# A change to a kernel

A Trainium2 kernel in Tile for eight cores. Each change is traced through the code before it is run; then its result is given, and at the end why.

## The inputs

From the reference program:

~~~python
kernel_name = 'mk_adaln_d1_jaxref_r8_ad3f20'
_drawn_inputs = setup_float32
def setup_float32(seed: int=0):
    np.random.seed(seed)
    _w = jnp.asarray
    def _L0_attn_setup():
        import jax, jax.numpy as jnp
        import numpy as np
        NUM_HEADS = 16
        LN_EPS = 1e-05
        key = jax.random.key(0)
        ks = jax.random.split(key, 5)
        B, S, E = (4, 128, 128)
        x = jax.random.normal(ks[0], (B, S, E), dtype=jnp.float32)
        Wq = jax.random.normal(ks[1], (E, E), dtype=jnp.float32) * E ** (-0.5)
        Wk = jax.random.normal(ks[2], (E, E), dtype=jnp.float32) * E ** (-0.5)
        Wv = jax.random.normal(ks[3], (E, E), dtype=jnp.float32) * E ** (-0.5)
        Wo = jax.random.normal(ks[4], (E, E), dtype=jnp.float32) * E ** (-0.5)
        gamma = jnp.ones((E,), dtype=jnp.float32)
        beta = jnp.zeros((E,), dtype=jnp.float32)
        return {'x': x, 'Wq': Wq, 'Wk': Wk, 'Wv': Wv, 'Wo': Wo, 'gamma': gamma, 'beta': beta}
    _L0_attn_in = _L0_attn_setup()
    def _L0_ffn_setup():
        import jax, jax.numpy as jnp
        import numpy as np
        E, K = (8, 2)
        key = jax.random.key(0)
        ks = jax.random.split(key, 5)
        B, S, H, I = (2, 128, 128, 512)
        scale_h = 1.0 / np.sqrt(H)
        scale_i = 1.0 / np.sqrt(I)
        return {'hidden_states': jax.random.normal(ks[0], (B, S, H), jnp.float32), 'conf_w': jax.random.normal(ks[1], (E, H), jnp.float32) * 0.1 * scale_h, 'conf_b': jnp.zeros((E,), jnp.float32), 'gate_w': jax.random.normal(ks[2], (E, I, H), jnp.float32) * scale_h, 'up_w': jax.random.normal(ks[3], (E, I, H), jnp.float32) * scale_h, 'down_w': jax.random.normal(ks[4], (E, H, I), jnp.float32) * scale_i, 'wealth': jnp.ones((E,), jnp.float32)}
    _L0_ffn_in = _L0_ffn_setup()
    _L0_c = _w((lambda *s: np.random.randn(*s).astype(np.float32) * 0.05)(8, 128))
    _L0_wmod = _w((lambda *s: np.random.randn(*s).astype(np.float32) * 0.05)(128, 6 * 128) * 128 ** (-0.5))
    _d = {'L0_attn_x': _L0_attn_in['x'], 'L0_attn_Wq': _L0_attn_in['Wq'], 'L0_attn_Wk': _L0_attn_in['Wk'], 'L0_attn_Wv': _L0_attn_in['Wv'], 'L0_attn_Wo': _L0_attn_in['Wo'], 'L0_attn_gamma': _L0_attn_in['gamma'], 'L0_attn_beta': _L0_attn_in['beta'], 'L0_ffn_conf_w': _L0_ffn_in['conf_w'], 'L0_ffn_conf_b': _L0_ffn_in['conf_b'], 'L0_ffn_gate_w': _L0_ffn_in['gate_w'], 'L0_ffn_up_w': _L0_ffn_in['up_w'], 'L0_ffn_down_w': _L0_ffn_in['down_w'], 'L0_ffn_wealth': _L0_ffn_in['wealth'], 'L0_c': _L0_c, 'L0_wmod': _L0_wmod}
    _x0 = _d['L0_attn_x']
    _d['L0_attn_x'] = jax.random.normal(jax.random.fold_in(jax.random.key(0), 1), (8, 512, 128), dtype=_x0.dtype)
    del _x0
    return _d
def setup_float32(seed=0):
    import zlib
    import numpy as np
    out = dict(_drawn_inputs(seed))
    spreads = {'L0_attn_gamma': (1.0, 0.2),
     'L0_attn_beta': (0.0, 0.33),
     'L0_ffn_conf_b': (0.0, 0.1),
     'L0_ffn_wealth': (1.0, 0.2)}
    factors = {}
    for name, (base, spread) in spreads.items():
        noise = np.random.default_rng([zlib.crc32(name.encode()), seed]).standard_normal(out[name].shape)
        drawn = base * np.exp(spread * noise) if base else spread * noise
        out[name] = jnp.asarray(drawn.astype(out[name].dtype))
    for name, factor in factors.items():
        out[name] = (out[name] * factor).astype(out[name].dtype)
    return out
def setup_inputs():
    return {k: jnp.asarray(v).astype(jnp.bfloat16) for k, v in setup_float32(0).items()}
~~~

## The kernel

This version passes the check below.

~~~python
import concourse.bass as bass
import concourse.tile as tile
from concourse import mybir
F32 = mybir.dt.float32
BF = mybir.dt.bfloat16
AF = mybir.ActivationFunctionType
OP = mybir.AluOpType
AX = mybir.AxisListType
CORES = ("core_a", "core_b", "hbm")
GROUP = [list(range(8))]
EPS = 1e-5
SCALE = 8 ** -0.5
LOW = -3.0e38
SHIFT = 44.0
LIMIT = 8.0 * (112.0 / SCALE) ** 4
def input_shard_spec():
    return {
        "L0_attn_x": (CORES, None, None),
        "L0_c": (CORES, None),
        "L0_ffn_gate_w": (CORES, None, None),
        "L0_ffn_up_w": (CORES, None, None),
        "L0_ffn_down_w": (CORES, None, None),
    }
def kernel(tc, ins, outs):
    nc = tc.nc
    V, S, T, G = nc.vector, nc.scalar, nc.tensor, nc.gpsimd
    out = outs[0]
    x_d = ins["L0_attn_x"]
    with tc.sbuf_pool(name="cst", bufs=1) as cst, tc.sbuf_pool(name="wk", bufs=3) as wk, \
            tc.psum_pool(name="sc", bufs=2) as scp, tc.psum_pool(name="one", bufs=1) as onep:
        def t(shape, dt, name):
            return cst.tile(shape, dt, name=name)
        def load(shape, name, src, eng=nc.sync):
            tl = t(shape, BF, name)
            eng.dma_start(out=tl[:], in_=src)
            return tl
        x_b = t([128, 4, 128], BF, "x_b")
        xv = x_d[0].rearrange("(t p) e -> p t e", p=128)
        wmod = t([128, 768], BF, "wmod")
        nc.sync.dma_start(out=x_b[:, 0], in_=xv[:, 0])
        c_col = load([128, 1], "c_col", ins["L0_c"][:, :].rearrange("o p -> p o"), nc.scalar)
        S.preload_act_table_set("exp_and_others")
        nc.sync.dma_start(out=wmod[:, 0:256], in_=ins["L0_wmod"][:, 0:256])
        nc.sync.dma_start(out=x_b[:, 1:4], in_=xv[:, 1:4])
        raw = {n: load([128, 128], "raw" + n, ins["L0_attn_" + n][:, :]) for n in ("Wq", "Wk", "Wv")}
        nc.sync.dma_start(out=wmod[:, 256:768], in_=ins["L0_wmod"][:, 256:768])
        raw["Wo"] = load([128, 128], "rawWo", ins["L0_attn_Wo"][:, :])
        gam = load([128, 1], "gam", ins["L0_attn_gamma"][:].unsqueeze(1))
        bet = load([128, 1], "bet", ins["L0_attn_beta"][:].unsqueeze(1))
        cw = load([8, 128], "cw", ins["L0_ffn_conf_w"][:, :])
        gw = load([128, 4, 128], "gw", ins["L0_ffn_gate_w"][0].rearrange("(p c) h -> p c h", c=4))
        uw = load([128, 4, 128], "uw", ins["L0_ffn_up_w"][0].rearrange("(p c) h -> p c h", c=4))
        dw = load([128, 128, 4], "dw", ins["L0_ffn_down_w"][0].rearrange("h (p c) -> h p c", c=4))
        cb_row = load([1, 8], "cb_row", ins["L0_ffn_conf_b"][:].unsqueeze(0))
        wl = load([128, 8], "wl", ins["L0_ffn_wealth"][:].unsqueeze(0).broadcast_to([128, 8]))
        hT = t([128, 512], BF, "hT")
        WT = {n: t([128, 128], BF, n + "T") for n in ("Wq", "Wk", "Wv", "Wo", "Wg", "Wc")}
        QT = t([128, 4, 512], BF, "QT")
        KT = t([128, 4, 512], BF, "KT")
        mine = t([128, 1536], BF, "mine")
        every = t([128, 8, 1536], BF, "every")
        bw = t([128, 128], F32, "bw")
        xb = t([128, 4, 128], F32, "xb")
        x1 = t([128, 4, 128], F32, "x1")
        h2T = t([128, 512], BF, "h2T")
        hcT = t([128, 8, 512], BF, "hcT")
        cmb = t([128, 4, 8], BF, "cmb")
        cwT = t([128, 8], BF, "cwT")
        wlh = t([128, 8], F32, "wlh")
        gbb = t([128, 128], F32, "gbb")
        mod = t([128, 6], F32, "mod")
        ca1 = t([128, 1], F32, "ca1")
        cb1 = t([128, 1], F32, "cb1")
        ga = t([128, 1], F32, "ga")
        sb = t([128, 1], F32, "sb")
        sil = t([128, 1], BF, "sil")
        sg = t([128, 1], F32, "sg")
        ident = t([128, 128], BF, "ident")
        mhalf = t([128, 4], F32, "mhalf")
        m16 = t([128, 16], F32, "m16")
        hm = t([128, 4], F32, "hm")
        hb = t([128, 128], BF, "hb")
        peak = t([128, 8], F32, "peak")
        prod = t([128, 4], BF, "prod")
        scl = t([128, 4], F32, "scl")
        shift = t([128, 1], F32, "shift")
        mj = t([128, 4], F32, "mj")
        Vp = t([128, 4, 16, 9], BF, "Vp")
        ones1 = t([1, 128], BF, "ones1")
        top = t([128, 8], F32, "top")
        cent = t([128, 128], BF, "cent")
        caus = t([128, 128], BF, "caus")
        rs1 = t([128, 4], F32, "rs1")
        mv1 = t([128, 4, 2], F32, "mv1")
        st1 = t([128, 4, 6], F32, "st1")
        obank = onep.tile([128, 2, 256], F32, name="O")
        def rstd(rs, var, n):
            G.tensor_scalar(out=rs, in0=var, scalar1=EPS, scalar2=None, op0=OP.add)
            G.tensor_tensor(out=rs, in0=rs, in1=mhalf[:, 0:n], op=OP.pow)
        z1 = t([128, 4, 128], BF, "z1")
        def norm1(eng, b):
            eng.tensor_scalar(out=z1[:, b], in0=x_b[:, b], scalar1=mv1[:, b, 0:1], scalar2=rs1[:, b:b + 1],
                              op0=OP.subtract, op1=OP.mult)
        def select(tile_, op, fill, base, pattern, cm):
            G.affine_select(out=tile_, in_=tile_, compare_op=op, fill=fill, base=base, pattern=pattern, channel_multiplier=cm)
        def clampgate(dst, src, n, nm):
            hi = t([128, n], F32, "ch" + nm)
            lo = t([128, n], F32, "cl" + nm)
            pos = t([128, n], F32, "cp" + nm)
            G.tensor_scalar(out=hi[:], in0=src, scalar1=0.5, scalar2=0.25, op0=OP.mult, op1=OP.max)
            G.tensor_scalar(out=lo[:], in0=src, scalar1=0.5, scalar2=-0.25, op0=OP.mult, op1=OP.min)
            G.tensor_scalar(out=pos[:], in0=src, scalar1=0.0, scalar2=None, op0=OP.is_ge)
            G.tensor_tensor(out=hi[:], in0=hi[:], in1=lo[:], op=OP.subtract)
            G.tensor_tensor(out=hi[:], in0=hi[:], in1=pos[:], op=OP.mult)
            G.tensor_tensor(out=dst, in0=hi[:], in1=lo[:], op=OP.add)
        def tok(b):
            return slice(b * 128, (b + 1) * 128)
        def bound(b, sq, bank):
            nps = onep.tile([128, 2, 128], F32, name=bank)
            T.matmul(out=nps[:].rearrange("p a q -> p (a q)"), lhsT=hb[:], rhs=sq[:].rearrange("p a q -> p (a q)"),
                     start=True, stop=True)
            cur, old = peak[:, 2 * b:2 * b + 2], peak[:, 2 * max(b - 1, 0):2 * max(b - 1, 0) + 2]
            V.tensor_reduce(out=cur, in_=nps[:], axis=AX.X, op=OP.max)
            V.scalar_tensor_tensor(out=cur, in0=cur, scalar=1e8, in1=old, op0=OP.min, op1=OP.max if b else OP.min)
            V.tensor_tensor(out=prod[:, b:b + 1], in0=cur[:, 0:1], in1=cur[:, 1:2], op=OP.mult)
            yield
            tps = onep.tile([128, 1], F32, name=bank)
            T.matmul(out=tps[:], lhsT=prod[:, b:b + 1].broadcast_to([128, 128]), rhs=prod[:, b:b + 1], start=True, stop=True)
            V.tensor_scalar(out=scl[:, b:b + 1], in0=tps[:], scalar1=LIMIT, scalar2=SCALE, op0=OP.is_le, op1=OP.mult)
        def qkv(b, tr, banks, split=False):
            sl = tok(b)
            zps = onep.tile([128, 128], BF, name=tr)
            T.transpose(out=zps[:], in_=z1[:, b], identity=ident[:])
            V.tensor_scalar(out=hT[:, sl], in0=zps[:], scalar1=ca1[:], scalar2=mod[:, 0:1], op0=OP.mult, op1=OP.add)
            yield
            if len(banks) == 3:
                kp, qp, vp = (onep.tile([128, 128], F32, name=n)[:] for n in banks)
            elif split:
                kp = onep.tile([128, 128], F32, name=banks[0])[:]
                ps = onep.tile([128, 2, 128], F32, name=banks[1])
                qp, vp = ps[:, 0], ps[:, 1]
            else:
                ps = onep.tile([128, 3, 128], F32, name=banks[0])
                kp, qp, vp = (ps[:, i] for i in range(3))
            T.matmul(out=qp, lhsT=WT["Wq"][:], rhs=hT[:, sl], start=True, stop=True)
            T.matmul(out=kp, lhsT=WT["Wk"][:], rhs=hT[:, sl], start=True, stop=True)
            T.matmul(out=vp, lhsT=hT[:, sl], rhs=WT["Wv"][:], start=True, stop=True)
            V.tensor_tensor(out=QT[:, :, sl], in0=qp.unsqueeze(1).broadcast_to([128, 4, 128]),
                            in1=hm[:].unsqueeze(2).broadcast_to([128, 4, 128]), op=OP.mult)
            if b == 0 or split:
                if split:
                    yield
                for j in range(4):
                    S.copy(out=KT[32 * j:32 * j + 32, j, sl], in_=kp[32 * j:32 * j + 32])
            else:
                V.tensor_tensor(out=KT[:, :, sl], in0=kp.unsqueeze(1).broadcast_to([128, 4, 128]),
                                in1=mj[:].unsqueeze(2).broadcast_to([128, 4, 128]), op=OP.mult)
            if b == 0:
                yield
            V.tensor_copy(out=Vp[:, b, :, 0:8], in_=vp.rearrange("p (d h) -> p h d", h=16))
            sq = wk.tile([128, 2, 128], BF, name="sq", bufs=2)
            if b < 2:
                S.activation(out=sq[:, 1], in_=kp, func=AF.Square)
                S.activation(out=sq[:, 0], in_=qp, func=AF.Square)
            else:
                yield
                S.activation(out=sq[:], in_=ps[:, 0:2], func=AF.Square)
            yield
            yield from bound(b, sq, ("m1", "m0", "w", "w")[b])
        recs = t([128, 4, 16], F32, "recs")
        def soft(qb):
            O = obank[:, qb % 2, 0:144].rearrange("p (h d) -> p h d", d=9)
            rec = recs[:, qb]
            V.tensor_scalar(out=rec, in0=O[:, :, 8], scalar1=1e-36, scalar2=None, op0=OP.max)
            V.reciprocal(out=rec, in_=rec)
            a = wk.tile([128, 16, 8], BF, name="a", bufs=4)
            V.tensor_tensor(out=a[:], in0=O[:, :, 0:8], in1=rec.unsqueeze(2).broadcast_to([128, 16, 8]), op=OP.mult)
            return a
        def chain(qb, a):
            sl = tok(qb)
            ms = "m1" if qb % 2 else "m0"
            af = a[:].rearrange("p h d -> p (h d)")
            yield
            zp2 = onep.tile([128, 128], BF, name=ms)
            T.transpose(out=zp2[:], in_=af, identity=ident[:])
            st2 = wk.tile([128, 6], F32, name="st2")
            V.bn_stats(out=st2[:], in_=af)
            mv2 = wk.tile([128, 2], F32, name="mv2")
            V.bn_aggr(out=mv2[:], in_=st2[:])
            rs2 = wk.tile([128, 1], F32, name="rs2")
            rstd(rs2[:], mv2[:, 1:2], 1)
            lnT = wk.tile([128, 128], BF, name="lnT")
            V.tensor_copy(out=lnT[:], in_=zp2[:])
            yield
            ops = onep.tile([128, 128], F32, name=ms)
            T.matmul(out=ops[:], lhsT=lnT[:], rhs=WT["Wc"][:], start=True, stop=True)
            yield
            V.scalar_tensor_tensor(out=x1[:, qb], in0=ops[:], scalar=rs2[:], in1=xb[:, qb], op0=OP.mult, op1=OP.add)
            st3 = wk.tile([128, 6], F32, name="st3")
            V.bn_stats(out=st3[:], in_=x1[:, qb])
            mv3 = wk.tile([128, 2], F32, name="mv3")
            V.bn_aggr(out=mv3[:], in_=st3[:])
            rs3 = wk.tile([128, 1], F32, name="rs3")
            rstd(rs3[:], mv3[:, 1:2], 1)
            yield
            yield
            z3 = wk.tile([128, 128], BF, name="z3")
            V.tensor_scalar(out=z3[:], in0=x1[:, qb], scalar1=mv3[:, 0:1], scalar2=rs3[:], op0=OP.subtract, op1=OP.mult)
            yield
            zp3 = onep.tile([128, 128], BF, name=ms)
            T.transpose(out=zp3[:], in_=z3[:], identity=ident[:])
            V.tensor_scalar(out=h2T[:, sl], in0=zp3[:], scalar1=cb1[:], scalar2=sb[:], op0=OP.mult, op1=OP.add)
            yield
            lps = onep.tile([128, 8], F32, name=ms)
            T.matmul(out=lps[:], lhsT=h2T[:, sl], rhs=cwT[:], start=True, stop=False)
            T.matmul(out=lps[:], lhsT=ones1[:], rhs=cb_row[:], start=False, stop=True)
            yield
            th = wk.tile([128, 8], F32, name="th")
            S.activation(out=th[:], in_=lps[:], func=AF.Tanh, scale=0.5)
            bid = wk.tile([128, 8], F32, name="bid")
            V.scalar_tensor_tensor(out=bid[:], in0=th[:], scalar=1.0, in1=wlh[:], op0=OP.add, op1=OP.mult)
            m8 = wk.tile([128, 8], F32, name="m8")
            V.max(out=m8[:], in_=bid[:])
            mid = wk.tile([128, 1], F32, name="mid")
            V.tensor_scalar(out=mid[:], in0=m8[:, 0:1], scalar1=m8[:, 1:2], scalar2=-0.5, op0=OP.add, op1=OP.mult)
            V.tensor_copy(out=top[:, 0:2], in_=m8[:, 0:2])
            rep = wk.tile([128, 8], F32, name="rep")
            V.match_replace(out=rep[:], in_to_replace=top[:], in_values=bid[:], imm_value=LOW)
            yield
            tw = wk.tile([128, 8], F32, name="tw")
            S.activation(out=tw[:], in_=bid[:], func=AF.Tanh, bias=mid[:])
            V.tensor_scalar(out=rep[:], in0=rep[:], scalar1=LOW / 2, scalar2=0.5, op0=OP.is_le, op1=OP.mult)
            V.scalar_tensor_tensor(out=cmb[:, qb], in0=tw[:], scalar=1.0, in1=rep[:], op0=OP.add, op1=OP.mult)
            yield
            for q in range(2):
                bps = onep.tile([128, 4, 128], F32, name=ms)
                for e in range(4):
                    T.matmul(out=bps[:, e], lhsT=cmb[:, qb, 4 * q + e:4 * q + e + 1].broadcast_to([128, 128]), rhs=ident[:],
                             start=True, stop=True)
                V.tensor_tensor(out=hcT[:, 4 * q:4 * q + 4, sl], in0=bps[:], in1=h2T[:, sl].unsqueeze(1).broadcast_to([128, 4, 128]),
                                op=OP.mult)
                yield
        def expert_weights():
            for i, src in enumerate((lambda c: gw[:, c, :], lambda c: uw[:, c, :], lambda c: dw[:, :, c])):
                ps = onep.tile([128, 512], BF, name="w")
                for c in range(4):
                    T.transpose(out=ps[:, c * 128:(c + 1) * 128], in_=src(c), identity=ident[:])
                V.tensor_copy(out=mine[:, i * 512:(i + 1) * 512], in_=ps[:])
                yield
            with tc.collective(replica_groups=GROUP, shared_outs=[every[:]], sems=1) as cc:
                (recv,) = cc.sems
                cc.remote_dma_broadcast_einops(every[:], mine[:], remote_sem=recv, repeat="R p f -> S p R f")
                cc.wait_inc(recv, 16, acquire=[every[:]])
        def out_gates():
            mps = onep.tile([128, 4], F32, name="m1")
            for k in range(4):
                T.matmul(out=mps[:, k:k + 1], lhsT=wmod[:, (k + 2) * 128:(k + 3) * 128], rhs=sil[:], start=True, stop=True)
            V.tensor_copy(out=mod[:, 2:6], in_=mps[:])
            clampgate(ga[:], mod[:, 2:3], 1, "a")
            G.tensor_scalar(out=cb1[:], in0=mod[:, 4:5], scalar1=0.5, scalar2=1.0, op0=OP.mult, op1=OP.add)
            G.tensor_scalar(out=sb[:], in0=mod[:, 3:4], scalar1=0.5, scalar2=None, op0=OP.mult)
        def out_weights():
            V.tensor_scalar(out=raw["Wo"][:], in0=raw["Wo"][:], scalar1=ga[:], scalar2=None, op0=OP.mult)
            G.tensor_scalar(out=wlh[:], in0=wl[:], scalar1=0.5, scalar2=None, op0=OP.mult)
            yield
            ps = onep.tile([128, 2, 128], BF, name="m1")
            T.transpose(out=ps[:, 0], in_=raw["Wo"][:], identity=ident[:])
            T.transpose(out=ps[:, 1, 0:8], in_=cw[:], identity=ident[0:8, 0:8])
            V.tensor_copy(out=WT["Wo"][:], in_=ps[:, 0])
            V.tensor_copy(out=cwT[:], in_=ps[:, 1, 0:8])
            V.tensor_scalar(out=WT["Wg"][:], in0=WT["Wo"][:], scalar1=gam[:], scalar2=None, op0=OP.mult)
            yield
            ps = onep.tile([128, 3, 128], F32, name="m1")
            T.matmul(out=ps[:, 0], lhsT=cent[:], rhs=WT["Wg"][:], start=True, stop=True)
            T.matmul(out=ps[:, 1], lhsT=bet[:].broadcast_to([128, 128]), rhs=WT["Wo"][:], start=True, stop=True)
            T.matmul(out=ps[:, 2], lhsT=sil[:].broadcast_to([128, 128]), rhs=wmod[:, 640:768], start=True, stop=True)
            V.tensor_copy(out=WT["Wc"][:], in_=ps[:, 0])
            V.tensor_copy(out=bw[:], in_=ps[:, 1])
            V.tensor_copy(out=gbb[:], in_=ps[:, 2])
            for b in range(4):
                G.tensor_tensor(out=xb[:, b], in0=x_b[:, b], in1=bw[:], op=OP.add)
                yield
        queue = []
        def tick():
            for gen in queue[:]:
                if next(gen, "end") == "end":
                    queue.remove(gen)
        def finish(gen):
            for _ in gen:
                pass
        orders = ([0], [0, 1], [0, 1, 2], [0, 1, 3, 2])
        units = [(qb, kb, hh) for qb in range(4) for kb in orders[qb] for hh in range(2)]
        scores, probs, souts = {}, {}, {}
        def score(k):
            if k >= len(units):
                return
            qb, kb, hh = units[k]
            sp = scores[k] = scp.tile([128, 2, 4, 128], F32, name="sc")
            for _ in range((0, 1, 1, 1, 1, 1, 0, 0)[k] if k < 8 else 0):
                T.matmul(out=sp[:, 0], lhsT=zer[:, 0:128], rhs=zer[:], start=True, stop=True)
            for jj in range(2):
                T.matmul(out=sp[:, jj], lhsT=KT[:, 2 * hh + jj, tok(kb)], rhs=QT[:, :, tok(qb)], start=True, stop=True)
        def expo(k):
            qb, kb, hh = units[k]
            P = probs[k] = wk.tile([128, 8, 128], BF, name="P", bufs=5)
            S.activation(out=P[:], in_=scores[k][:].rearrange("p a b q -> p (a b) q"), func=AF.Exp, scale=scl[:, qb:qb + 1], bias=shift[:])
            if kb == qb:
                if qb == 0:
                    V.tensor_tensor(out=P[:], in0=P[:], in1=caus[:].unsqueeze(1).broadcast_to([128, 8, 128]), op=OP.mult)
                else:
                    select(P[:], OP.is_ge, 0.0, 0, [[0, 8], [1, 128]], -1)
        def pv(k, half):
            if k < 0 or k >= len(units):
                return
            qb, kb, hh = units[k]
            O = obank[:, qb % 2, 0:144].rearrange("p (h d) -> p h d", d=9)
            first = k == 0 or units[k - 1][0] != qb
            last = (k + 1 == len(units) or units[k + 1][0] != qb)
            for i in range(4 * half, 4 * half + 4):
                h = 8 * hh + i
                T.matmul(out=O[:, h], lhsT=probs[k][:, i], rhs=Vp[:, kb, h], start=(first and i == 0), stop=last,
                         skip_group_check=True)
            if last and half == 1:
                souts[qb] = soft(qb)
                queue.append(chain(qb, souts[qb]))
        hids, ffns, ys = {}, {}, {}
        hits = t([128, 1], F32, "hits")
        slow = False
        def gateup(k):
            if k >= 32:
                return
            g, e = divmod(k, 8)
            if k == 2 or (k >= 9 and k % 3 == 0):
                gt, ut = (onep.tile([128, 4, 128], F32, name=n)[:] for n in ("w", "m1" if k == 2 else "m0"))
            else:
                gu = scp.tile([128, 2, 4, 128], F32, name="sc")
                gt, ut = gu[:, 0], gu[:, 1]
            ffns[k] = (gt, ut)
            for c in range(4):
                T.matmul(out=gt[:, c], lhsT=every[:, e, c * 128:(c + 1) * 128], rhs=h2T[:, tok(g)], start=True, stop=True)
            for c in range(4):
                T.matmul(out=ut[:, c], lhsT=every[:, e, 512 + c * 128:512 + (c + 1) * 128], rhs=hcT[:, e, tok(g)],
                         start=True, stop=True)
        def hidden(k):
            if k >= 32:
                return
            gt, ut = ffns[k]
            sg_ = wk.tile([128, 4, 128], BF, name="sg_")
            S.activation(out=sg_[:], in_=gt, func=AF.Silu)
            if 1 < k < 16 and k % 2:
                us = wk.tile([128, 4, 128], BF, name="us")
                S.copy(out=us[:], in_=ut)
                ut = us[:]
            hid = hids[k] = wk.tile([128, 4, 128], BF, name="hid")
            V.tensor_tensor(out=hid[:], in0=ut, in1=sg_[:], op=OP.mult)
        def down(k):
            if k < 0:
                return
            g, e = divmod(k, 8)
            if e == 0:
                ys[g] = onep.tile([128, 128], F32, name="m1")[:] if g == 2 else obank[:, g % 2, 0:128]
            y = ys[g]
            for c in range(4):
                T.matmul(out=y, lhsT=hids[k][:, c], rhs=every[:, e, 1024 + c * 128:1024 + (c + 1) * 128],
                         start=(e == 0 and c == 0), stop=(e == 7 and c == 3), skip_group_check=True)
            if e == 7 and slow:
                emit(g, y, wk.tile([128, 128], BF, name="res"), "sallr%d" % g, 128)
            elif e == 7:
                wide = 130 if g == 2 else 128
                res = wk.tile([128, wide], BF, name="res%d" % wide, bufs=1 if g == 2 else 3)
                if g == 2:
                    G.tensor_copy(out=res[:, 128:130], in_=hits[:].broadcast_to([128, 2]))
                rets[g] = emit(g, y, res, "allr%d" % g, wide)
        rets = {}
        def emit(g, y, res, nm, wide):
            if True:
                yg = wk.tile([128, 128], F32, name="yg")
                V.tensor_tensor(out=yg[:], in0=y, in1=gbb[:], op=OP.mult)
                V.tensor_tensor(out=res[:, 0:128], in0=yg[:], in1=x1[:, g], op=OP.add)
                allr = t([128, 8, wide], BF, nm)
                with tc.collective(replica_groups=GROUP, shared_outs=[allr[:]], sems=1) as cc:
                    (recv2,) = cc.sems
                    cc.remote_dma_broadcast_einops(allr[:], res[:], remote_sem=recv2, repeat="R p f -> S p R f")
                    cc.wait_inc(recv2, 16, acquire=[allr[:]])
                nc.sync.dma_start(out=out[:, tok(g), :].rearrange("r p e -> p r e"), in_=allr[:, :, 0:128])
                return allr
        def guard():
            mr = t([128, 1], F32, "mr")
            V.tensor_reduce(out=mr[:], in_=recs[:].rearrange("p a b -> p (a b)"), axis=AX.X, op=OP.max)
            V.tensor_scalar(out=mr[:], in0=mr[:], scalar1=1e30, scalar2=None, op0=OP.is_gt)
            V.scalar_tensor_tensor(out=hits[:], in0=scl[:, 3:4], scalar=SCALE / 2, in1=mr[:], op0=OP.is_lt, op1=OP.add)
        def fallback():
            for qb in range(4):
                n = (qb + 1) * 128
                a = t([128, 16, 8], BF, "sa%d" % qb)
                for h in range(16):
                    j, r = divmod(h, 4)
                    sp = scp.tile([128, 2, 4, 128], F32, name="sc")
                    T.matmul(out=sp[:, 0].rearrange("p a q -> p (a q)")[:, 0:n], lhsT=QT[:, r, tok(qb)], rhs=KT[:, j, 0:n],
                             start=True, stop=True)
                    ss = wk.tile([128, 512], F32, name="ss")
                    V.tensor_copy(out=ss[:, 0:n], in_=sp[:, 0].rearrange("p a q -> p (a q)")[:, 0:n])
                    select(ss[:, n - 128:n], OP.is_ge, LOW, 0, [[-1, 128]], 1)
                    mx = wk.tile([128, 1], F32, name="mx")
                    V.tensor_reduce(out=mx[:], in_=ss[:, 0:n], axis=AX.X, op=OP.max)
                    V.tensor_scalar(out=mx[:], in0=mx[:], scalar1=-SCALE, scalar2=None, op0=OP.mult)
                    pr = wk.tile([128, 512], BF, name="pr")
                    S.activation(out=pr[:, 0:n], in_=ss[:, 0:n], func=AF.Exp, scale=SCALE, bias=mx[:])
                    pt = onep.tile([128, 512], BF, name="w")
                    for kb in range(qb + 1):
                        T.transpose(out=pt[:, tok(kb)], in_=pr[:, tok(kb)], identity=ident[:])
                    ptb = wk.tile([128, 512], BF, name="ptb")
                    V.tensor_copy(out=ptb[:, 0:n], in_=pt[:, 0:n])
                    o = onep.tile([128, 9], F32, name="m0")
                    for kb in range(qb + 1):
                        T.matmul(out=o[:], lhsT=ptb[:, tok(kb)], rhs=Vp[:, kb, h], start=(kb == 0), stop=(kb == qb))
                    rec = wk.tile([128, 1], F32, name="srec")
                    V.reciprocal(out=rec[:], in_=o[:, 8:9])
                    V.tensor_scalar(out=a[:, h], in0=o[:, 0:8], scalar1=rec[:], scalar2=None, op0=OP.mult)
                finish(chain(qb, a))
            for k in range(32):
                gateup(k)
                hidden(k)
                down(k)
        E = mybir.EngineType
        with tc.manual_schedule(engines={E.PE, E.Activation, E.DVE, E.Pool, E.SP}):
            zer = t([128, 512], BF, "zer")
            V.memset(zer[:], 0.0)
            warm = onep.tile([128, 512], F32, name="m0")
            for _ in range(7):
                T.matmul(out=warm[:], lhsT=zer[:, 0:128], rhs=zer[:], start=True, stop=True)
            V.memset(ident[:], 0.0)
            V.memset(m16[:], 1.0)
            V.memset(mhalf[:], -0.5)
            select(ident[:], OP.not_equal, 1.0, 0, [[-1, 128]], 1)
            select(m16[:], OP.is_ge, 0.0, 0, [[-8, 16]], 1)
            select(m16[:], OP.is_ge, 0.0, 7, [[8, 16]], -1)
            G.memset(caus[:], 1.0)
            select(caus[:], OP.is_ge, 0.0, 0, [[1, 128]], -1)
            G.memset(ones1[:], 1.0)
            G.memset(top[:], LOW)
            G.memset(cent[:], -1.0 / 128)
            select(cent[:], OP.not_equal, 127.0 / 128, 0, [[-1, 128]], 1)
            V.memset(Vp[:], 1.0)
            V.memset(KT[:], 0.0)
            V.memset(shift[:], -SHIFT)
            V.tensor_reduce(out=mj[:], in_=m16[:].rearrange("p (j r) -> p j r", r=4), axis=AX.X, op=OP.add)
            V.tensor_scalar(out=mj[:], in0=mj[:], scalar1=0.0, scalar2=None, op0=OP.is_gt)
            V.tensor_copy(out=hb[:].rearrange("p (h d) -> p h d", d=8), in_=m16[:].unsqueeze(2).broadcast_to([128, 16, 8]))
            V.tensor_reduce(out=hm[:], in_=m16[:].rearrange("p (j r) -> p r j", r=4), axis=AX.X, op=OP.add)
            S.activation(out=sg[:], in_=c_col[:], func=AF.Tanh, scale=0.5)
            def bn(b):
                V.bn_stats(out=st1[:, b], in_=x_b[:, b])
            def aggr(b):
                V.bn_aggr(out=mv1[:, b], in_=st1[:, b])
            bn(0)
            aggr(0)
            rstd(rs1[:, 0:1], mv1[:, 0:1, 1], 1)
            V.scalar_tensor_tensor(out=sil[:], in0=sg[:], scalar=1.0, in1=c_col[:], op0=OP.add, op1=OP.mult)
            mps = onep.tile([128, 2], F32, name="m0")
            for k in range(2):
                T.matmul(out=mps[:, k:k + 1], lhsT=wmod[:, k * 128:(k + 1) * 128], rhs=sil[:], start=True, stop=True)
            V.tensor_scalar(out=ca1[:], in0=mps[:, 1:2], scalar1=0.5, scalar2=1.0, op0=OP.mult, op1=OP.add)
            V.tensor_scalar(out=mod[:, 0:1], in0=mps[:, 0:1], scalar1=0.5, scalar2=None, op0=OP.mult)
            bn(1)
            norm1(V, 0)
            aggr(1)
            rstd(rs1[:, 1:2], mv1[:, 1:2, 1], 1)
            wpa = scp.tile([128, 2, 1024], BF, name="sc")
            wpb = scp.tile([128, 2, 1024], BF, name="sc")
            for _ in range(1):
                T.matmul(out=obank[:].rearrange("p a b -> p (a b)"), lhsT=zer[:, 0:128], rhs=zer[:], start=True, stop=True)
            first = qkv(0, "w", ("m0", "m1", "w"))
            for i, n in enumerate(("Wq", "Wk")):
                T.transpose(out=wpa[:, i, 0:128], in_=raw[n][:], identity=ident[:])
                S.copy(out=WT[n][:], in_=wpa[:, i, 0:128])
            next(first)
            for _ in range(1):
                T.matmul(out=obank[:].rearrange("p a b -> p (a b)"), lhsT=zer[:, 0:128], rhs=zer[:], start=True, stop=True)
            T.transpose(out=wpb[:, 0, 0:128], in_=raw["Wv"][:], identity=ident[:])
            S.copy(out=WT["Wv"][:], in_=wpb[:, 0, 0:128])
            bn(2)
            bn(3)
            next(first)
            for _ in range(2):
                T.matmul(out=obank[:].rearrange("p a b -> p (a b)"), lhsT=zer[:, 0:128], rhs=zer[:], start=True, stop=True)
            score(0)
            norm1(V, 1)
            next(first)
            next(first)
            aggr(2)
            aggr(3)
            rstd(rs1[:, 2:4], mv1[:, 2:4, 1], 2)
            norm1(G, 2)
            second = qkv(1, "m0", ("m0", "w"), split=True)
            next(second)
            finish(first)
            score(1)
            out_gates()
            next(second)
            expo(0)
            next(second)
            score(2)
            expo(1)
            third = qkv(2, "w", ("w",))
            next(third)
            finish(second)
            norm1(G, 3)
            queue += [third, out_weights()]
            for k in range(2, len(units)):
                n = len(units) - 1
                if k + 1 < len(units):
                    score(k + 1)
                else:
                    gateup(0)
                expo(k)
                pv(k - 2, 0)
                pv(k - 2, 1)
                tick()
                if k == 3:
                    queue.append(expert_weights())
                if k == 6:
                    queue.append(qkv(3, "w", ("w",)))
            pv(n - 1, 0)
            pv(n - 1, 1)
            hidden(0)
            gateup(1)
            pv(n, 0)
            pv(n, 1)
            last = queue.pop()
            hidden(1)
            tick()
            gateup(2)
            for k in range(0, 32):
                hidden(k + 2)
                if k == 0:
                    queue.append(last)
                if k == 14:
                    guard()
                if k == 4:
                    clampgate(gbb[:], gbb[:], 128, "b")
                down(k)
                gateup(k + 3)
                tick()
            flags = t([128, 8], BF, "flags")
            V.tensor_copy(out=flags[:], in_=rets[2][:, :, 128])
            onec = t([128, 1], BF, "onec")
            G.memset(onec[:], 1.0)
            fps = onep.tile([1, 8], F32, name="w")
            T.matmul(out=fps[:], lhsT=onec[:], rhs=flags[:], start=True, stop=True)
            tot = t([1, 1], F32, "tot")
            V.tensor_reduce(out=tot[:], in_=fps[:], axis=AX.X, op=OP.add)
            bad = t([1, 1], mybir.dt.int32, "bad")
            V.tensor_scalar(out=bad[:], in0=tot[:], scalar1=0.5, scalar2=None, op0=OP.is_ge)
            val = nc.values_load(bad[:], min_val=0, max_val=1)
        slow = True
        with tc.If(val == 1, preferred_fallthrough_block=False):
            fallback()
~~~

## The check

Each version is built for the chip and then run in the instruction-level simulator with its race detector on. The run must end, and the outputs must be finite and agree with the reference within bounds. A version can fail by a data race, a semaphore race, a deadlock, NaN or inf, wrong values, a read of memory that it has not written, or a refusal by the build. The simulator fills memory that was never written with NaN and refuses most reads of bytes that still belong to an earlier tile. Tile gives a tile its slot at its first write; tiles of one tag take their slots in the order in which the code first writes them, while other ready work may be reordered; a deadlock over slots is found when the kernel is built.

## Change 1, to the kernel above

~~~diff
--- before.py
+++ after.py
@@ -115,58 +115,85 @@
             G.tensor_tensor(out=dst, in0=hi[:], in1=lo[:], op=OP.add)
         def tok(b):
             return slice(b * 128, (b + 1) * 128)
-        def bound(b, sq, bank):
-            nps = onep.tile([128, 2, 128], F32, name=bank)
-            T.matmul(out=nps[:].rearrange("p a q -> p (a q)"), lhsT=hb[:], rhs=sq[:].rearrange("p a q -> p (a q)"),
+        def bound(b, sq, nps):
+            T.matmul(out=nps.rearrange("p a q -> p (a q)"), lhsT=hb[:], rhs=sq[:].rearrange("p a q -> p (a q)"),
                      start=True, stop=True)
-            cur, old = peak[:, 2 * b:2 * b + 2], peak[:, 2 * max(b - 1, 0):2 * max(b - 1, 0) + 2]
-            V.tensor_reduce(out=cur, in_=nps[:], axis=AX.X, op=OP.max)
-            V.scalar_tensor_tensor(out=cur, in0=cur, scalar=1e8, in1=old, op0=OP.min, op1=OP.max if b else OP.min)
-            V.tensor_tensor(out=prod[:, b:b + 1], in0=cur[:, 0:1], in1=cur[:, 1:2], op=OP.mult)
-            yield
-            tps = onep.tile([128, 1], F32, name=bank)
-            T.matmul(out=tps[:], lhsT=prod[:, b:b + 1].broadcast_to([128, 128]), rhs=prod[:, b:b + 1], start=True, stop=True)
-            V.tensor_scalar(out=scl[:, b:b + 1], in0=tps[:], scalar1=LIMIT, scalar2=SCALE, op0=OP.is_le, op1=OP.mult)
-        def qkv(b, tr, banks, split=False):
+            cur = peak[:, 2 * b:2 * b + 2]
+            V.tensor_reduce(out=cur, in_=nps, axis=AX.X, op=OP.max)
+            if b:
+                V.tensor_tensor(out=cur[:, 0:1], in0=cur[:, 0:1], in1=peak[:, 2 * b - 2:2 * b - 1], op=OP.max)
+            V.tensor_scalar(out=prod[:, b:b + 1], in0=cur[:, 0:1], scalar1=cur[:, 1:2], scalar2=1e15, op0=OP.mult, op1=OP.min)
+            yield
+            tps = nps[:, 0, 0:1]
+            T.matmul(out=tps, lhsT=prod[:, b:b + 1].broadcast_to([128, 128]), rhs=prod[:, b:b + 1], start=True, stop=True)
+            V.tensor_scalar(out=scl[:, b:b + 1], in0=tps, scalar1=LIMIT, scalar2=SCALE, op0=OP.is_le, op1=OP.mult)
+        def qkv(b, tr, banks):
             sl = tok(b)
             zps = onep.tile([128, 128], BF, name=tr)
             T.transpose(out=zps[:], in_=z1[:, b], identity=ident[:])
             V.tensor_scalar(out=hT[:, sl], in0=zps[:], scalar1=ca1[:], scalar2=mod[:, 0:1], op0=OP.mult, op1=OP.add)
             yield
-            if len(banks) == 3:
-                kp, qp, vp = (onep.tile([128, 128], F32, name=n)[:] for n in banks)
-            elif split:
+            sq = wk.tile([128, 2, 128], BF, name="sq", bufs=2)
+            def project(ps, n):
+                if n == "Wv":
+                    T.matmul(out=ps, lhsT=hT[:, sl], rhs=WT[n][:], start=True, stop=True)
+                else:
+                    T.matmul(out=ps, lhsT=WT[n][:], rhs=hT[:, sl], start=True, stop=True)
+            def mask(dst, ps, m):
+                V.tensor_tensor(out=dst[:, :, sl], in0=ps.unsqueeze(1).broadcast_to([128, 4, 128]),
+                                in1=m[:].unsqueeze(2).broadcast_to([128, 4, 128]), op=OP.mult)
+            def kcopies(kp):
+                for j in range(4):
+                    S.copy(out=KT[32 * j:32 * j + 32, j, sl], in_=kp[32 * j:32 * j + 32])
+            def values(vp):
+                V.tensor_copy(out=Vp[:, b, :, 0:8], in_=vp.rearrange("p (d h) -> p h d", h=16))
+            if b == 0:
+                kp, qp = (onep.tile([128, 128], F32, name=n)[:] for n in banks[0:2])
+                ps = onep.tile([128, 2, 128], F32, name=banks[2])
+                q2, vp = ps[:, 0], ps[:, 1]
+                project(qp, "Wq")
+                project(q2, "Wq")
+                project(kp, "Wk")
+                project(vp, "Wv")
+                S.activation(out=sq[:, 1], in_=q2, func=AF.Square)
+                mask(QT, qp, hm)
+                S.activation(out=sq[:, 0], in_=kp, func=AF.Square)
+                kcopies(kp)
+                yield
+                yield from bound(b, sq, obank[:, 0].rearrange("p (a q) -> p a q", a=2))
+                yield
+                values(vp)
+            elif b == 1:
                 kp = onep.tile([128, 128], F32, name=banks[0])[:]
                 ps = onep.tile([128, 2, 128], F32, name=banks[1])
                 qp, vp = ps[:, 0], ps[:, 1]
+                project(qp, "Wq")
+                project(kp, "Wk")
+                project(vp, "Wv")
+                mask(QT, qp, hm)
+                yield
+                S.activation(out=sq[:, 0], in_=kp, func=AF.Square)
+                S.activation(out=sq[:, 1], in_=qp, func=AF.Square)
+                values(vp)
+                yield
+                nps = onep.tile([128, 2, 128], F32, name=banks[2])
+                yield from bound(b, sq, nps[:])
+                yield
+                kcopies(kp)
             else:
                 ps = onep.tile([128, 3, 128], F32, name=banks[0])
                 kp, qp, vp = (ps[:, i] for i in range(3))
-            T.matmul(out=qp, lhsT=WT["Wq"][:], rhs=hT[:, sl], start=True, stop=True)
-            T.matmul(out=kp, lhsT=WT["Wk"][:], rhs=hT[:, sl], start=True, stop=True)
-            T.matmul(out=vp, lhsT=hT[:, sl], rhs=WT["Wv"][:], start=True, stop=True)
-            V.tensor_tensor(out=QT[:, :, sl], in0=qp.unsqueeze(1).broadcast_to([128, 4, 128]),
-                            in1=hm[:].unsqueeze(2).broadcast_to([128, 4, 128]), op=OP.mult)
-            if b == 0 or split:
-                if split:
-                    yield
-                for j in range(4):
-                    S.copy(out=KT[32 * j:32 * j + 32, j, sl], in_=kp[32 * j:32 * j + 32])
-            else:
-                V.tensor_tensor(out=KT[:, :, sl], in0=kp.unsqueeze(1).broadcast_to([128, 4, 128]),
-                                in1=mj[:].unsqueeze(2).broadcast_to([128, 4, 128]), op=OP.mult)
-            if b == 0:
-                yield
-            V.tensor_copy(out=Vp[:, b, :, 0:8], in_=vp.rearrange("p (d h) -> p h d", h=16))
-            sq = wk.tile([128, 2, 128], BF, name="sq", bufs=2)
-            if b < 2:
-                S.activation(out=sq[:, 1], in_=kp, func=AF.Square)
-                S.activation(out=sq[:, 0], in_=qp, func=AF.Square)
-            else:
+                project(qp, "Wq")
+                project(kp, "Wk")
+                project(vp, "Wv")
+                mask(QT, qp, hm)
+                mask(KT, kp, mj)
                 yield
                 S.activation(out=sq[:], in_=ps[:, 0:2], func=AF.Square)
-            yield
-            yield from bound(b, sq, ("m1", "m0", "w", "w")[b])
+                values(vp)
+                yield
+                nps = onep.tile([128, 2, 128], F32, name=banks[0])
+                yield from bound(b, sq, nps[:])
         recs = t([128, 4, 16], F32, "recs")
         def soft(qb):
             O = obank[:, qb % 2, 0:144].rearrange("p (h d) -> p h d", d=9)
@@ -388,7 +415,9 @@
             mr = t([128, 1], F32, "mr")
             V.tensor_reduce(out=mr[:], in_=recs[:].rearrange("p a b -> p (a b)"), axis=AX.X, op=OP.max)
             V.tensor_scalar(out=mr[:], in0=mr[:], scalar1=1e30, scalar2=None, op0=OP.is_gt)
-            V.scalar_tensor_tensor(out=hits[:], in0=scl[:, 3:4], scalar=SCALE / 2, in1=mr[:], op0=OP.is_lt, op1=OP.add)
+            ms = t([128, 1], F32, "ms")
+            V.tensor_reduce(out=ms[:], in_=scl[:], axis=AX.X, op=OP.min)
+            V.scalar_tensor_tensor(out=hits[:], in0=ms[:], scalar=SCALE / 2, in1=mr[:], op0=OP.is_lt, op1=OP.add)
         def fallback():
             for qb in range(4):
                 n = (qb + 1) * 128
@@ -481,30 +510,32 @@
             S.copy(out=WT["Wv"][:], in_=wpb[:, 0, 0:128])
             bn(2)
             bn(3)
-            next(first)
             for _ in range(2):
                 T.matmul(out=obank[:].rearrange("p a b -> p (a b)"), lhsT=zer[:, 0:128], rhs=zer[:], start=True, stop=True)
-            score(0)
-            norm1(V, 1)
             next(first)
             next(first)
+            norm1(V, 1)
+            score(0)
+            next(first)
+            second = qkv(1, "m0", ("m0", "w", "m1"))
+            finish(first)
+            next(second)
+            expo(0)
             aggr(2)
             aggr(3)
             rstd(rs1[:, 2:4], mv1[:, 2:4, 1], 2)
             norm1(G, 2)
-            second = qkv(1, "m0", ("m0", "w"), split=True)
             next(second)
-            finish(first)
             score(1)
+            next(second)
             out_gates()
             next(second)
-            expo(0)
+            score(2)
             next(second)
-            score(2)
             expo(1)
+            finish(second)
             third = qkv(2, "w", ("w",))
             next(third)
-            finish(second)
             norm1(G, 3)
             queue += [third, out_weights()]
             for k in range(2, len(units)):
@@ -517,7 +548,7 @@
                 pv(k - 2, 0)
                 pv(k - 2, 1)
                 tick()
-                if k == 3:
+                if k == 5:
                     queue.append(expert_weights())
                 if k == 6:
                     queue.append(qkv(3, "w", ("w",)))
~~~

### Trace

1. The diff, hunk by hunk.
   - `bound` takes an access pattern `nps` instead of a tag, keeps a running max of column 0 only, caps `prod` at 1e15, and puts `tps` inside `nps`.
   - `qkv` is rewritten per block. Block 0 uses tags m0, m1, w plus `obank[:, 0]`, block 1 uses m0, w, m1, and blocks 2 and 3 use w. The order of `sq`, `KT` and `Vp` writes changes.
   - `guard` adds the tile `ms` [128,1] and takes a min over `scl`.
   - The prologue reorders the `next` calls on `first` and `second`, and the scores, exps and `out_gates`.
   - `expert_weights` is queued at k == 5 instead of 3.

2. Does every `sq` have K in column 0, as the new running max needs? Block 0 has `S.activation(out=sq[:, 0], in_=kp` and `sq[:, 1], in_=q2`. Block 1 writes kp to 0 and qp to 1. Blocks 2 and 3 square `ps[:, 0:2]` with `kp, qp, vp = (ps[:, i] ...)`, so K is again first. Query block b sees keys of blocks 0..b, so max K so far times the current Q max is a valid bound. For b=1 the max reads `peak[:, 0:1]`, written at b=0; for b=3 it reads `peak[:, 4:5]`, written at b=2. The scale is right.

3. Can the cap overflow? 1e15 squared is 1e30, and 128 partitions sum to about 1.3e32, finite in fp32. `LIMIT` is about 8e10, far below the cap, so a capped block is still rejected.

4. Since Q is no longer accumulated, `scl[:, 3]` no longer covers earlier queries. `guard` now has `V.tensor_reduce(out=ms[:], in_=scl[:], ... OP.min)`. Columns 0 to 3 are all written by `bound` before the down loop's k == 14. A zero in any column gives `hits` 1. Covered, with no unwritten byte. The name `ms` in `chain` is a Python string, not a tile.

5. Generator counts for `first`:
   - #1 ends after `hT`.
   - #2 projects, squares, masks and makes the `KT` copies.
   - #3 does the `nps` matmul, the reduce and `prod`.
   - #4 does `tps` and `scl[:, 0]`, and stops at the yield after `bound`.
   - `finish` runs `values(vp)`.

   The prologue makes one early call, two after the two zero matmuls, and one after `score(0)`. `WT["Wv"]` is copied before #2, so `project(vp, "Wv")` reads written weights. `score(0)` follows `mask(QT...)` and `kcopies` from #2. `expo(0)` follows #4, so `scl[:, 0]` exists.

6. Slots for `first`. Tag w carries `zps`, read by the `hT` instruction, then the [128,2,128] `ps`, held until `values(vp)`. Does any w tile come between #2 and `finish(first)`? The printed lines are `norm1(V, 1)`, `score(0)` and the creation of `second`, whose body has not started. None. m0 takes `kp` after the `mps` readers `ca1` and `mod`; m1 takes `qp` as its first user.

7. Slots for `second`. Its #1 writes `zps` in m0; the two readers of the old `kp`, Square and `kcopies`, were emitted in #2 of `first`. Its #2 writes `kp` in m0 after `hT` read `zps`, and `ps` in w after `values` of block 0. #3 squares both and runs `values`. `out_gates` then puts `mps` in m1, whose earlier `qp` was read by the mask. #4 puts `nps` in m1 after the `mod[:, 2:6]` copy, and #5 reads `tps` from it. `finish(second)` copies `KT` from the m0 `kp`. No other m0 tile is opened between #2 and there. `third` then opens w after `ps` lost its last reader at #3. No cycle over slots.

8. Readers of the late `KT` block 1: `score(1)` and `score(2)` are units (0,0,1) and (1,0,0), both kb=0. Unit 4 is the first with kb=1, and `score(4)` is issued at k=3, after `finish(second)`. `score(2)` reads `QT` block 1, masked in #2 of `second`. Score slots: `score(2)` reuses the slot of `score(0)`, whose `expo(0)` came earlier; `score(3)` at k=2 reuses that of `score(1)`, after `expo(1)`.

9. `obank[:, 0]` now holds block 0's `nps`: 256 fp32, 1 KiB of the 2 KiB bank. Who else touches it? The zero matmuls come before on the same TensorE queue. The Trainium skill's PSUM page says matmuls write in issue order. The reduce and the `scl` read are VectorE accesses of the same Tile tile, so Tile's dependencies hold `tps` behind the reduce, and `pv(0, 0)` at k=2 behind the `scl` read. Could its stale bits leak into `O`? `pv` starts with `start=(first and i == 0)`, and the PSUM page says such a matmul clears the bits of the whole bank, so the later heads overwrite. Closed.

10. `tps = nps[:, 0, 0:1]` reuses a byte range the reduce has read. The `tps` matmul needs `prod`, which needs the reduce, so a true dependency stands there besides the write-after-read.

11. Tag w in the loop. `third`: k=2 `ps`, k=3 square and values, k=4 `nps`, k=5 `tps` and its end. With `nps` now held across a yield, does `expert_weights` open w between k=4 and k=5? It is appended after the tick of k=5, so it runs at k=6, 7, 8, with the collective at k=9. `qkv(3)`, appended at k=6, opens `zps` at k=7 after the expert copy in the same tick, `ps` at k=8 after the last expert copy, squares at k=9, `nps` at k=10 and `tps` at k=11. No w tile opens inside any of these spans. `expo(6)` wants `scl[:, 2]` from k=5; `expo(12)` wants `scl[:, 3]` from k=11. `score(12)` at k=11 uses `QT` block 3 from k=8.

12. The collective moves two ticks later on every core alike. `gateup(0)`, its first consumer, is at k=19, and the wait with `acquire=[every[:]]` is unchanged. `chain(0)` still starts at k=3; `out_weights` finishes `WT["Wc"]` at k=4 before `chain` uses it at k=5. m0 and m1 have no new users in the loop.

13. Bank sharing of ScalarE and VectorE: block 1's `qp` and `vp` share w, with Square on S and `values` on V. The PSUM page calls two engines on one bank a collision, but both belong to one tile, and Tile serializes same-bank pairs of two engines. In block 0, `q2` and `vp` get the same ordering.

14. Operands: `tensor_scalar` with a [128,1] fp32 pointer and an immediate is a legal VectorE form; each instruction has at most one PSUM tensor input. `nps` reshapes are contiguous. Added SBUF is one 4-byte column, and PSUM stays at 4 score banks plus O, m0, m1, w.

15. Weighing: no fault appeared. The riskiest new access is block 0's bound inside `obank`, closed by the tracked tile and by the clearing first `pv` matmul. Next is the longer hold of w, closed by the `k == 5` line. The forecast is a pass.

Verdict before the run: it passes the check (chance of passing: 88 in 100).

### Result

The version passed the check.

## Why change 1 passed

A near version deadlocked:

~~~text
concourse.bass_interp.DeadlockException: Deadlock detected!
Tile w_433 (needed by I-434, InstMatmult from kernel.py::274) is waiting for a slot of tag 'w' (without tag= or offset=, a tile's tag is its name) of pool 'one' (bufs=1); all of that tag's slots are held by w_409.
If the tiles on a line above must be live at the same time, raise bufs= for their tag or give some of them another tag.
Core 0, ins I-435, InstMatmult from kernel.py::274 deadlocked waiting for instruction I-434, InstMatmult from kernel.py::274 to start in instruction I-435
[cut]
~~~

From that version to this one:

~~~diff
--- before.py
+++ after.py
@@ -549,5 +549,5 @@
                 pv(k - 2, 1)
                 tick()
-                if k == 3:
+                if k == 5:
                     queue.append(expert_weights())
                 if k == 6:
~~~

The tightest place is tag `w`, which has one buffer. In the third block's `qkv`, `ps` and then `nps` both open `w`, and `nps` now stays in use across the yield inside `bound` until `tps` and `scl` are written.

With `if k == 5:`, `expert_weights()` is appended after the tick at k=5. By then `third` has run its steps at k=2 (`ps`), k=3 (squares, `values`), k=4 (`nps`) and k=5 (`tps`). The first expert tile is therefore written at k=6, after the last reader of `nps`.

The near version differs only in `if k == 3:`. There the generator is first advanced at k=4. `third` stands earlier in `queue`, so `nps` opens first and the expert `ps` is requested in the same tick, before the `tps` matmul of k=5 has been issued. TensorE is under `manual_schedule`, so that later matmul stays behind the waiting expert transpose, and the slot is never released.

The message fits: `w_433` waits for `w`, held by `w_409`, and I-435 waits for I-434 to start. Counted from the hunk headers of change 1, line 274 is the `T.transpose` in `expert_weights`, so `w_433` is the expert tile. The message does not name `w_409`, but in the printed order block 2's `nps` is the only `w` tile with a use still to be issued there.

On a chip. No chip run of this version is shown, and a pass in the simulator leaves that open.

The trace in hindsight. The forecast was right. Step 11 decided it: it runs tag `w` tick by tick, sees `nps` "held across a yield", and closes the doubt with the append after the tick of k=5, so that the experts run at k=6, 7 and 8. Recounted, those ticks hold, as do k=7 to k=11 for `qkv(3)`. The pass settles, for the simulator, the slot doubts of steps 6, 7 and 11, the `obank` reuse of step 9 and the shared banks of step 13. Step 13 rests on Tile's ordering of same-bank pairs, not on printed waits. The fallback branch's values are not shown by the result.

To carry over. When a change keeps a single-buffer PSUM tile in use across a generator's yield, list tick by tick every other generator that opens the same tag, and check that the tile's last reader is issued before the next tile's first write.
